# Reordered setup phase of a conditioned-LoRA kernel: input loads split across queues and semaphores, weight transposes moved ahead of the low-rank product, finer waits before the main products

A Trainium2 kernel in raw Bass, reviewed for correctness before it was run.

## The reference

~~~python
import numpy as np
import jax
import jax.numpy as jnp
def _softmax(x, axis=-1):
    return jax.nn.softmax(x, axis=axis)
def _gelu(x):
    return jax.nn.gelu(x, approximate=True)
def _silu(x):
    return jax.nn.silu(x)
def _sigmoid(x):
    return jax.nn.sigmoid(x)
def _layernorm(x, axis=-1, eps=1e-05):
    m = jnp.mean(x, axis=axis, keepdims=True)
    v = jnp.var(x, axis=axis, keepdims=True)
    return (x - m) / jnp.sqrt(v + eps)
def _scatter_add(tgt, idx, src, axis=0):
    return tgt.at[idx].add(src)
def _segment_sum(src, seg, n):
    return jax.ops.segment_sum(src, seg, n)
kernel_name = 'mk_cond_resid_d2_seqx_r8_f5f0dd'
def setup_inputs(seed: int=0):
    np.random.seed(seed)
    _w = jnp.asarray
    def _rec_inputs():
        import jax
        import jax.numpy as jnp
        _rk = jax.random.key(seed)
        x = -7.109e-05 + 0.9999 * jax.random.normal(jax.random.fold_in(_rk, 1), (64, 32, 512), jnp.float32)
        _lenS = 32 - jax.random.randint(jax.random.fold_in(_rk, 7), (64,), 0, max(1, 32 // 4) + 1, jnp.int32)
        _lenS2 = 32 - jax.random.randint(jax.random.fold_in(_rk, 8), (64,), 0, max(1, 32 // 4) + 1, jnp.int32)
        itok_B_0_15 = jax.random.randint(jax.random.fold_in(_rk, 11), (64,), 0, 16, jnp.int32)
        itok_B_0_2 = jax.random.randint(jax.random.fold_in(_rk, 12), (64,), 0, 3, jnp.int32)
        return (x, itok_B_0_15, itok_B_0_2)
    x, itok_B_0_15, itok_B_0_2 = _rec_inputs()
    def _L0_cond_setup():
        import jax, jax.numpy as jnp
        import numpy as np
        NUM_CONDITIONS = 16
        IN_CH = 32
        OUT_CH = 32
        B = 64
        T = 512
        key = jax.random.key(seed)
        k_x, k_w, k_c = jax.random.split(key, 3)
        x = jax.random.normal(k_x, (B, IN_CH, T), dtype=jnp.float32)
        bound = float(np.sqrt(6.0 / IN_CH))
        weights = jax.random.uniform(k_w, (NUM_CONDITIONS, IN_CH, OUT_CH), dtype=jnp.float32, minval=-bound, maxval=bound)
        condition = jax.random.randint(k_c, (B,), 0, NUM_CONDITIONS, dtype=jnp.int64)
        return {'x': x, 'weights': weights, 'condition': condition}
    _L0_cond_all = _L0_cond_setup()
    _L0_cond_in = {k: v for k, v in _L0_cond_all.items() if k in ('weights',)}
    del _L0_cond_all
    def _L1_cond_setup():
        import jax, jax.numpy as jnp
        import numpy as np
        B, S, D_IN, D_OUT = (4, 256, 512, 512)
        R, NUM_LABELERS = (32, 5)
        LORA_SCALING = 16 / 32
        key = jax.random.key(seed)
        k1, k2, k3, k4, k5 = jax.random.split(key, 5)
        x = jax.random.normal(k1, (B, S, D_IN), dtype=jnp.float32)
        labeler_index = jax.random.randint(k2, (B,), 0, NUM_LABELERS, dtype=jnp.int64)
        W = jax.random.normal(k3, (D_OUT, D_IN), dtype=jnp.float32) * 0.02
        lora_A = jax.random.normal(k4, (NUM_LABELERS, D_IN, R), dtype=jnp.float32) * 0.02
        lora_B_w = jax.random.normal(k5, (D_OUT, R), dtype=jnp.float32) * 0.02
        return {'x': x, 'labeler_index': labeler_index, 'W': W, 'lora_A': lora_A, 'lora_B_w': lora_B_w}
    _L1_cond_all = _L1_cond_setup()
    _L1_cond_in = {k: v for k, v in _L1_cond_all.items() if k in ('W', 'lora_A', 'lora_B_w')}
    del _L1_cond_all
    return {'x': x, 'itok_B_0_15': itok_B_0_15, 'itok_B_0_2': itok_B_0_2, 'L0_cond_weights': _L0_cond_in['weights'], 'L1_cond_W': _L1_cond_in['W'], 'L1_cond_lora_A': _L1_cond_in['lora_A'], 'L1_cond_lora_B_w': _L1_cond_in['lora_B_w']}
def reference(x, itok_B_0_15, itok_B_0_2, L0_cond_weights, L1_cond_W, L1_cond_lora_A, L1_cond_lora_B_w):
    import jax
    import jax.numpy as jnp
    def _L0_cond_ref(x, weights, condition):
        import jax, jax.numpy as jnp
        import numpy as np
        NUM_CONDITIONS = 16
        IN_CH = 32
        OUT_CH = 32
        B = 64
        T = 512
        W = weights[condition]
        return jnp.einsum('bct,bcd->bdt', x, W)
    def _L1_cond_ref(x, labeler_index, W, lora_A, lora_B_w):
        import jax, jax.numpy as jnp
        import numpy as np
        B, S, D_IN, D_OUT = (4, 256, 512, 512)
        R, NUM_LABELERS = (32, 5)
        LORA_SCALING = 16 / 32
        base = jnp.einsum('bsi,oi->bso', x, W)
        labelers_A = lora_A[labeler_index]
        low = jnp.einsum('bsi,bir->bsr', x, labelers_A)
        delta = jnp.einsum('bsr,or->bso', low, lora_B_w) * LORA_SCALING
        return base + delta
    x = x + _L0_cond_ref(x, L0_cond_weights, itok_B_0_15)
    x = x + _L1_cond_ref(x, itok_B_0_2, L1_cond_W, L1_cond_lora_A, L1_cond_lora_B_w)
    return x
_drawn_inputs = setup_inputs
def setup_inputs(seed=0):
    import zlib
    import numpy as np
    out = dict(_drawn_inputs(seed))
    spreads = {}
    factors = {}
    for name, (base, spread) in spreads.items():
        noise = np.random.default_rng([zlib.crc32(name.encode()), seed]).standard_normal(out[name].shape)
        drawn = base * np.exp(spread * noise) if base else spread * noise
        out[name] = jnp.asarray(drawn.astype(out[name].dtype))
    for name, factor in factors.items():
        out[name] = (out[name] * factor).astype(out[name].dtype)
    return out
~~~

## The kernel before

This version passed the check below.

~~~python
from contextlib import ExitStack
import concourse.bass as bass
from concourse import mybir
F32 = mybir.dt.float32
F32R = mybir.dt.float32r
I32 = mybir.dt.int32
ALU = mybir.AluOpType
COPY = mybir.ActivationFunctionType.Copy
P = 128
def conditioned_lora_kernel(nc, x, cond, label, W0, W, A, Bw, out):
    B, S, T = x.shape
    NL, _, R = A.shape
    O = W.shape[0]
    BT = P // S
    TILES = B // BT
    PAIRS = TILES // 2
    C = T // P
    OC = O // P
    Q = P // R
    ROWS = 2 * P
    LOOPS = PAIRS // 2 - 1
    assert S == R == 32 and NL == Q + 1 and T == O == 512
    x_pair = x.rearrange("(k u b) s t -> k (b s) u t", u=2, b=BT)
    out_pair = out.rearrange("(k u b) s t -> k (b s) u t", u=2, b=BT)
    out_tile = out.rearrange("(k b) s t -> k (b s) t", b=BT)
    W0_rows = W0.rearrange("n c d -> (n c) d")
    with ExitStack() as ctx:
        def sb(name, shape, dt=F32):
            return ctx.enter_context(nc.sbuf_tensor(name, shape, dt))
        def ps(name, shape):
            return ctx.enter_context(nc.psum_tensor(name, shape, F32))
        def sem(name):
            return ctx.enter_context(nc.semaphore(name))
        ident = sb("ident", [P, P])
        fold_id = sb("fold_id", [P, R])
        fold_r = sb("fold_r", [P, Q, R], F32R)
        block = sb("block", [P, BT])
        p_num = sb("p_num", [P, 1])
        group = sb("group", [P, 1])
        row_of = sb("row_of", [P, 1])
        cond_b = sb("cond_b", [P, B], I32)
        label_b = sb("label_b", [P, B], I32)
        w0_row = sb("w0_row", [P, TILES], I32)
        keep = sb("keep", [P, B])
        w_sb = sb("w_sb", [P, OC, T])
        a_sb = sb("a_sb", [P, NL, C, R])
        bw_sb = sb("bw_sb", [P, OC, R])
        bw_rep = sb("bw_rep", [P, OC, Q, R])
        a0_rep = sb("a0_rep", [P, C, Q, R])
        a_diff = sb("a_diff", [P, C, Q, R])
        ad_hi = sb("ad_hi", [P, C, Q, R], F32R)
        ad_lo = sb("ad_lo", [P, C, Q, R], F32R)
        b_stack = sb("b_stack", [P, O], F32R)
        a0_stack = sb("a0_stack", [P, T], F32R)
        m_hi = sb("m_hi", [P, C, O], F32R)
        m_lo = sb("m_lo", [P, C, O], F32R)
        w0_sel = sb("w0_sel", [P, TILES, S])
        x_sb = sb("x_sb", [P, 2, 2, T])
        mix = sb("mix", [P, 2, S])
        diag = sb("diag", [P, 2, 2, BT, S])
        x1_hi = sb("x1_hi", [P, 2, C, ROWS], F32R)
        x1_lo = sb("x1_lo", [P, 2, C, ROWS], F32R)
        kept = sb("kept", [P, ROWS])
        kept_hi = sb("kept_hi", [P, ROWS], F32R)
        kept_lo = sb("kept_lo", [P, ROWS], F32R)
        low_stack = sb("low_stack", [P, ROWS], F32R)
        y_sb = sb("y_sb", [P, TILES, O])
        p_mix = [ps(f"p_mix{i}", [P, C, P]) for i in range(2)]
        p_y = [ps(f"p_y{i}", [P, O]) for i in range(4)]
        p_low = ps("p_low", [P, O])
        p_fold = ps("p_fold", [P, O])
        s_index_in = sem("s_index_in")
        s_bw_in = sem("s_bw_in")
        s_a_in = sem("s_a_in")
        s_w_in = [sem(f"s_w_in{i}") for i in range(OC)]
        s_x_in = [sem(f"s_x_in{i}") for i in range(2)]
        s_w0_in = [sem(f"s_w0_in{i}") for i in range(3)]
        s_y_out = sem("s_y_out")
        s_pool = sem("s_pool")
        s_dve = sem("s_dve")
        s_group = sem("s_group")
        s_w0_row = sem("s_w0_row")
        s_rep = sem("s_rep")
        s_diag = sem("s_diag")
        s_adiff = sem("s_adiff")
        s_adhi = sem("s_adhi")
        s_adlo = sem("s_adlo")
        s_bT = sem("s_bT")
        s_aT = sem("s_aT")
        s_bhi = sem("s_bhi")
        s_ahi = sem("s_ahi")
        s_stacks = sem("s_stacks")
        s_m = sem("s_m")
        s_mlo = sem("s_mlo")
        s_bd = sem("s_bd")
        s_mixed = sem("s_mixed")
        s_x1hi = sem("s_x1hi")
        s_x1lo = sem("s_x1lo")
        s_low = sem("s_low")
        s_low_read = sem("s_low_read")
        s_kepthi = sem("s_kepthi")
        s_keptlo = sem("s_keptlo")
        s_fold = sem("s_fold")
        s_foldhi = sem("s_foldhi")
        s_stack = sem("s_stack")
        s_y = sem("s_y")
        s_y_copied = sem("s_y_copied")
        s_last = sem("s_last")
        blk = ctx.enter_context(nc.Block())
        @blk.sync
        def _(sp):
            sp.dma_start(cond_b[:], cond.partition_broadcast(P)).then_inc(s_index_in, 16)
            sp.dma_start(label_b[:], label.partition_broadcast(P)).then_inc(s_index_in, 16)
            sp.dma_start(x_sb[:, 0], x_pair[0]).then_inc(s_x_in[0], 16)
            sp.dma_start(a_sb[:], A.rearrange("l (c p) r -> p l c r", p=P)).then_inc(s_a_in, 16)
            sp.dma_start(x_sb[:, 1], x_pair[1]).then_inc(s_x_in[1], 16)
            def load(p, slot):
                sp.wait_ge(s_mixed, 2 * p - 2)
                sp.dma_start(x_sb[:, slot], x_pair[p]).then_inc(s_x_in[slot], 16)
            def store(p):
                sp.wait_ge(s_y_copied, C + 2 * p + 2)
                sp.dma_start(out_pair[p], y_sb[:, bass.ds(2 * p, 2)]).then_inc(s_y_out, 16)
            with sp.Fori(0, LOOPS) as g:
                for slot in range(2):
                    load(2 * g + slot + 2, slot)
                    store(2 * g + slot)
            store(PAIRS - 2)
            sp.wait_ge(s_y_copied, C + TILES - 1)
            sp.dma_start(out_tile[TILES - 2], y_sb[:, TILES - 2]).then_inc(s_y_out, 16)
            sp.wait_ge(s_last, 1)
            sp.dma_start(out_tile[TILES - 1], y_sb[:, TILES - 1]).then_inc(s_y_out, 16)
            sp.wait_ge(s_y_out, 16 * (PAIRS + 1))
        @blk.gpsimd
        def _(pool):
            nc.gpsimd.iota(p_num[:], pattern=[[0, 1]], base=0, channel_multiplier=1,
                           allow_small_or_imprecise_dtypes=True).then_inc(s_pool, 1)
            pool.wait_ge(s_pool, 1)
            nc.gpsimd.memset(ident[:], 0.0).then_inc(s_pool, 1)
            pool.wait_ge(s_pool, 2)
            nc.gpsimd.affine_select(out=ident[:], in_=ident[:], compare_op=ALU.not_equal, fill=1.0, base=0,
                                    pattern=[[-1, P]], channel_multiplier=1).then_inc(s_pool, 1)
            pool.wait_ge(s_pool, 3)
            nc.gpsimd.memset(fold_id[:], 0.0).then_inc(s_pool, 1)
            for j in range(Q):
                pool.wait_ge(s_pool, 4 + j)
                nc.gpsimd.affine_select(out=fold_id[:], in_=fold_id[:], compare_op=ALU.not_equal, fill=1.0,
                                        base=-R * j, pattern=[[-1, R]], channel_multiplier=1).then_inc(s_pool, 1)
            pool.wait_ge(s_w0_row, BT)
            for t in range(TILES):
                nc.gpsimd.indirect_dma_start(
                    out=w0_sel[:, t, :], out_offset=None, in_=W0_rows,
                    in_offset=bass.IndirectOffsetOnAxis(ap=w0_row[:, t:t + 1], axis=0),
                ).then_inc(s_w0_in[min(t // 2, 2)], 16)
        @blk.scalar
        def _(act):
            act.dma_start(bw_sb[:], Bw.rearrange("(o p) r -> p o r", p=P)).then_inc(s_bw_in, 16)
            for o in range(OC):
                act.dma_start(w_sb[:, o], W[P * o:P * (o + 1), :]).then_inc(s_w_in[o], 16)
            def split_x1(t, slot, u):
                act.wait_ge(s_mixed, t + 1)
                nc.scalar.activation(x1_hi[:, slot, :, P * u:P * (u + 1)], p_mix[u][:], COPY).then_inc(s_x1hi, 1)
            act.wait_ge(s_bT, 1)
            nc.scalar.activation(b_stack[:], p_low[:], COPY).then_inc(s_bhi, 1)
            act.wait_ge(s_aT, 1)
            nc.scalar.activation(a0_stack[:], p_fold[:], COPY).then_inc(s_ahi, 1)
            act.wait_ge(s_adiff, 1)
            nc.scalar.activation(ad_hi[:], a_diff[:], COPY).then_inc(s_adhi, 1)
            for u in range(2):
                split_x1(u, 0, u)
            for c in range(C):
                act.wait_ge(s_m, c + 1)
                nc.scalar.activation(m_hi[:, c], p_y[c][:], COPY).then_inc(s_y_copied, 1)
            def pair(p, slot, mixes):
                act.wait_ge(s_low_read, p + 2)
                nc.scalar.activation(kept_hi[:], kept[:], COPY).then_inc(s_kepthi, 1)
                for u in range(2):
                    if mixes:
                        split_x1(2 * p + 2 + u, 1 - slot, u)
                    if u == 0:
                        act.wait_ge(s_fold, p + 1)
                        nc.scalar.activation(low_stack[:], p_fold[:, 0:ROWS], COPY).then_inc(s_foldhi, 1)
                for u in range(2 if mixes else 1):
                    act.wait_ge(s_y, 2 * p + u + 1)
                    nc.scalar.activation(y_sb[:, bass.ds(2 * p + u, 1)],
                                         p_y[2 * slot + u][:].unsqueeze(1), COPY).then_inc(s_y_copied, 1)
            with act.Fori(0, LOOPS) as g:
                for slot in range(2):
                    pair(2 * g + slot, slot, True)
            pair(PAIRS - 2, 0, True)
            pair(PAIRS - 1, 1, False)
        @blk.vector
        def _(dve):
            chain = [0]
            def then_wait(ins):
                chain[0] += 1
                ins.then_inc(s_dve, 1)
                dve.wait_ge(s_dve, chain[0])
            def split_x1(t, slot, u):
                dve.wait_ge(s_x1hi, t + 1)
                cols = slice(P * u, P * (u + 1))
                nc.vector.tensor_tensor(x1_lo[:, slot, :, cols], p_mix[u][:], x1_hi[:, slot, :, cols].bitcast(F32),
                                        ALU.subtract).then_inc(s_x1lo, 1)
            def block_diagonal(w0, slot, link):
                link(nc.vector.tensor_tensor(mix[:], w0, fold_id[:].unsqueeze(1).broadcast_to([P, 2, S]), ALU.add))
                nc.vector.tensor_tensor(diag[:, slot], mix[:].unsqueeze(2).broadcast_to([P, 2, BT, S]),
                                        block[:].unsqueeze(1).unsqueeze(3).broadcast_to([P, 2, BT, S]),
                                        ALU.mult).then_inc(s_bd, 1)
            for j in range(BT):
                nc.vector.memset(group[R * j:R * (j + 1)], float(j)).then_inc(s_group, 1)
            nc.vector.memset(block[:], 0.0).then_inc(s_group, 1)
            dve.wait_ge(s_group, BT + 1)
            for j in range(BT):
                nc.vector.memset(block[R * j:R * (j + 1), j:j + 1], 1.0).then_inc(s_group, 1)
            dve.wait_ge(s_pool, 1)
            then_wait(nc.vector.scalar_tensor_tensor(row_of[:], group[:], -float(R), p_num[:], ALU.mult, ALU.add))
            dve.wait_ge(s_index_in, 32)
            cond_v = cond_b[:].rearrange("p (k b) -> p b k", b=BT)
            for j in range(BT):
                quad = slice(R * j, R * (j + 1))
                nc.vector.tensor_scalar(w0_row[quad], cond_v[quad, j], float(S), row_of[quad, 0:1],
                                        ALU.mult, ALU.add).then_inc(s_w0_row, 1)
            nc.vector.tensor_scalar(keep[:], label_b[:], -1.0, group[:, 0:1], ALU.add,
                                    ALU.is_equal).then_inc(s_group, 1)
            dve.wait_ge(s_bw_in, 16)
            nc.vector.tensor_scalar(bw_rep[:], bw_sb[:].unsqueeze(2).broadcast_to([P, OC, Q, R]), 0.5, None,
                                    ALU.mult).then_inc(s_rep, 1)
            dve.wait_ge(s_a_in, 16)
            nc.vector.tensor_copy(a0_rep[:], a_sb[:, 0].unsqueeze(2).broadcast_to([P, C, Q, R])).then_inc(s_rep, 1)
            nc.vector.tensor_tensor(a_diff[:], a_sb[:, 1:NL].rearrange("p l c r -> p c l r"),
                                    a_sb[:, 0].unsqueeze(2).broadcast_to([P, C, Q, R]),
                                    ALU.subtract).then_inc(s_adiff, 1)
            dve.wait_ge(s_bhi, 1)
            for j, done in ((1, s_stacks), (3, s_low_read)):
                quad = slice(R * j, R * (j + 1))
                nc.vector.tensor_tensor(b_stack[quad], p_low[quad], b_stack[quad].bitcast(F32),
                                        ALU.subtract).then_inc(done, 1)
            dve.wait_ge(s_pool, 4 + Q)
            nc.vector.tensor_copy(fold_r[:], fold_id[:].unsqueeze(1).broadcast_to([P, Q, R])).then_inc(s_group, 1)
            dve.wait_ge(s_group, 2 * BT + 3)
            dve.wait_ge(s_ahi, 1)
            nc.vector.tensor_tensor(a0_stack[P // 2:P], p_fold[P // 2:P], a0_stack[P // 2:P].bitcast(F32),
                                    ALU.subtract).then_inc(s_stacks, 1)
            for o in range(OC):
                dve.wait_ge(s_w_in[o], 16)
                w_diag = w_sb[:, o, P * o:P * (o + 1)]
                nc.vector.tensor_tensor(w_diag, w_diag, ident[:], ALU.add).then_inc(s_diag, 1)
            dve.wait_ge(s_w0_in[0], 32)
            block_diagonal(w0_sel[:, 0:2], 0, then_wait)
            dve.wait_ge(s_adhi, 1)
            nc.vector.tensor_tensor(ad_lo[:], a_diff[:], ad_hi[:].bitcast(F32), ALU.subtract).then_inc(s_adlo, 1)
            for u in range(2):
                split_x1(u, 0, u)
            for c in range(C):
                dve.wait_ge(s_y_copied, c + 1)
                nc.vector.tensor_tensor(m_lo[:, c], p_y[c][:], m_hi[:, c].bitcast(F32),
                                        ALU.subtract).then_inc(s_mlo, 1)
            dve.wait_ge(s_w0_in[1], 32)
            block_diagonal(w0_sel[:, 2:4], 1, then_wait)
            before_loop = chain[0]
            def pair(p, slot, mixes, splits):
                dve.wait_ge(s_low, p + 1)
                labels = keep[:, bass.ds(2 * BT * p, 2 * BT)].unsqueeze(2).broadcast_to([P, 2 * BT, S])
                nc.vector.tensor_tensor(kept[:].rearrange("p (b s) -> p b s", s=S),
                                        p_low[:, 0:ROWS].rearrange("p (b s) -> p b s", s=S),
                                        labels, ALU.mult).then_inc(s_low_read, 1)
                dve.wait_ge(s_kepthi, p + 1)
                nc.vector.tensor_tensor(kept_lo[:], kept[:], kept_hi[:].bitcast(F32),
                                        ALU.subtract).then_inc(s_keptlo, 1)
                if mixes:
                    split_x1(2 * p + 2, 1 - slot, 0)
                dve.wait_ge(s_foldhi, p + 1)
                nc.vector.tensor_tensor(low_stack[P // 2:P], p_fold[P // 2:P, 0:ROWS],
                                        low_stack[P // 2:P].bitcast(F32), ALU.subtract).then_inc(s_stack, 1)
                if mixes:
                    split_x1(2 * p + 3, 1 - slot, 1)
                if splits:
                    dve.wait_ge(s_w0_in[2], 16 * (TILES - 4))
                    step = [0]
                    def link(ins):
                        step[0] += 1
                        ins.then_inc(s_dve, 1)
                        dve.wait_ge(s_dve, before_loop + p + step[0])
                    block_diagonal(w0_sel[:, bass.ds(2 * p + 4, 2)], slot, link)
            with dve.Fori(0, LOOPS) as g:
                for slot in range(2):
                    pair(2 * g + slot, slot, True, True)
            pair(PAIRS - 2, 0, True, False)
            pair(PAIRS - 1, 1, False, False)
            dve.wait_ge(s_y, TILES)
            nc.vector.tensor_copy(y_sb[:, TILES - 1], p_y[3][:]).then_inc(s_last, 1)
        @blk.tensor
        def _(pe):
            mm = nc.tensor.matmul
            def mix_tile(slot, u):
                for c in range(C):
                    last = mm(p_mix[u][:, c], x_sb[:, slot, u, P * c:P * (c + 1)], diag[:, slot, u],
                              start=(c == 0), stop=(c == C - 1))
                last.then_inc(s_mixed, 1)
            def low_pair(slot):
                for c in range(C):
                    mm(p_low[:, 0:ROWS], ad_hi[:, c], x1_hi[:, slot, c], start=(c == 0), stop=False)
                    mm(p_low[:, 0:ROWS], ad_hi[:, c], x1_lo[:, slot, c], start=False, stop=False)
                    last = mm(p_low[:, 0:ROWS], ad_lo[:, c], x1_hi[:, slot, c], start=False, stop=(c == C - 1))
                last.then_inc(s_low, 1)
            def main_tile(slot, u):
                y = p_y[2 * slot + u]
                rows = slice(P * u, P * (u + 1))
                for c in range(C):
                    mm(y[:], x1_hi[:, slot, c, rows], m_hi[:, c], start=(c == 0), stop=False)
                    mm(y[:], x1_hi[:, slot, c, rows], m_lo[:, c], start=False, stop=False)
                    mm(y[:], x1_lo[:, slot, c, rows], m_hi[:, c], start=False, stop=False)
            def fold_pair():
                mm(p_fold[:, 0:ROWS], fold_r[:], kept_hi[:], start=True, stop=False)
                mm(p_fold[:, 0:ROWS], fold_r[:], kept_lo[:], start=False, stop=True).then_inc(s_fold, 1)
            def delta_tile(slot, u):
                mm(p_y[2 * slot + u][:], low_stack[:, P * u:P * (u + 1)], b_stack[:],
                   start=False, stop=True).then_inc(s_y, 1)
            pe.wait_ge(s_pool, 3)
            pe.wait_ge(s_rep, 1)
            for o in range(OC):
                last = mm(p_low[:, P * o:P * (o + 1)], bw_rep[:, o], ident[:], start=(o == 0), stop=(o == OC - 1))
            last.then_inc(s_bT, 1)
            pe.wait_ge(s_rep, 2)
            for c in range(C):
                last = mm(p_fold[:, P * c:P * (c + 1)], a0_rep[:, c], ident[:], start=(c == 0), stop=(c == C - 1))
            last.then_inc(s_aT, 1)
            pe.wait_ge(s_stacks, 2)
            pe.wait_ge(s_low_read, 1)
            for c in range(C):
                mm(p_y[c][:], a0_stack[:, P * c:P * (c + 1)], b_stack[:], start=True, stop=False)
            for o in range(OC):
                pe.wait_ge(s_diag, o + 1)
                for c in range(C):
                    last = mm(p_y[c][:, P * o:P * (o + 1)], w_sb[:, o, P * c:P * (c + 1)], ident[:],
                              start=False, stop=(o == OC - 1))
                    if o == OC - 1:
                        last.then_inc(s_m, 1)
            pe.wait_ge(s_bd, 1)
            pe.wait_ge(s_x_in[0], 16)
            mix_tile(0, 0)
            mix_tile(0, 1)
            pe.wait_ge(s_adlo, 1)
            pe.wait_ge(s_mlo, C)
            def pair(p, slot, before, landed=None):
                mixes = landed is not None
                pe.wait_ge(s_x1lo, 2 * p + 2)
                pe.wait_ge(s_low_read, p + 1)
                low_pair(slot)
                if mixes:
                    pe.wait_ge(s_bd, p + 2)
                    pe.wait_ge(s_x_in[1 - slot], 16 * landed)
                    mix_tile(1 - slot, 0)
                pe.wait_ge(s_y_copied, C + 2 * before)
                main_tile(slot, 0)
                pe.wait_ge(s_keptlo, p + 1)
                fold_pair()
                if mixes:
                    mix_tile(1 - slot, 1)
                main_tile(slot, 1)
                pe.wait_ge(s_stack, p + 1)
                delta_tile(slot, 0)
                delta_tile(slot, 1)
            with pe.Fori(0, LOOPS) as g:
                for slot in range(2):
                    pair(2 * g + slot, slot, 2 * g, g + 1 + slot)
            pair(PAIRS - 2, 0, PAIRS - 2, PAIRS // 2)
            pair(PAIRS - 1, 1, PAIRS - 2)
_INS = ["x", "itok_B_0_15", "itok_B_0_2", "L0_cond_weights", "L1_cond_W", "L1_cond_lora_A", "L1_cond_lora_B_w"]
def kernel(**inputs):
    import numpy as np
    import concourse.bacc as bacc
    from concourse.bass_utils import run_bass_kernel_spmd
    nc = bacc.Bacc("TRN2", target_bir_lowering=False, num_devices=1)
    arrays, args = {}, []
    for name in _INS:
        a = np.ascontiguousarray(inputs[name])
        arrays[f"in_{name}"] = a
        args.append(nc.dram_tensor(f"in_{name}", a.shape, mybir.dt.from_np(a.dtype), kind="ExternalInput").ap())
    shape = inputs["x"].shape
    out = nc.dram_tensor("out_0", shape, F32, kind="ExternalOutput").ap()
    conditioned_lora_kernel(nc, *args, out)
    r = run_bass_kernel_spmd(nc, [arrays], core_ids=[0])
    return r.results[0]["out_0"]
~~~

## The change

The change shortens the prologue before the pipelined loop. The index, label and LoRA loads get their own semaphores, most of W moves to the SP queue, and each W block is given its identity and transposed as soon as it lands. The merged matrix is built in `p_y` with the W transposes first and the `a0_stack`/`b_stack` product last, so the first mix tiles and x1 splits can run in between. The main product then waits for `m_lo` chunk by chunk instead of for all four chunks at once.

~~~diff
--- before.py
+++ after.py
@@ -68,10 +68,12 @@
         p_mix = [ps(f"p_mix{i}", [P, C, P]) for i in range(2)]
         p_y = [ps(f"p_y{i}", [P, O]) for i in range(4)]
         p_low = ps("p_low", [P, O])
         p_fold = ps("p_fold", [P, O])
-        s_index_in = sem("s_index_in")
+        s_cond_in = sem("s_cond_in")
+        s_label_in = sem("s_label_in")
         s_bw_in = sem("s_bw_in")
+        s_a0_in = sem("s_a0_in")
         s_a_in = sem("s_a_in")
         s_w_in = [sem(f"s_w_in{i}") for i in range(OC)]
         s_x_in = [sem(f"s_x_in{i}") for i in range(2)]
         s_w0_in = [sem(f"s_w0_in{i}") for i in range(3)]
@@ -108,12 +110,17 @@
         s_last = sem("s_last")
         blk = ctx.enter_context(nc.Block())
         @blk.sync
         def _(sp):
-            sp.dma_start(cond_b[:], cond.partition_broadcast(P)).then_inc(s_index_in, 16)
-            sp.dma_start(label_b[:], label.partition_broadcast(P)).then_inc(s_index_in, 16)
+            A_v = A.rearrange("l (c p) r -> p l c r", p=P)
+            sp.dma_start(cond_b[:], cond.partition_broadcast(P)).then_inc(s_cond_in, 16)
+            for o in range(1, OC):
+                sp.dma_start(w_sb[:, o], W[P * o:P * (o + 1), :]).then_inc(s_w_in[o], 16)
+            sp.dma_start(a_sb[:, 0], A_v[:, 0]).then_inc(s_a0_in, 16)
             sp.dma_start(x_sb[:, 0], x_pair[0]).then_inc(s_x_in[0], 16)
-            sp.dma_start(a_sb[:], A.rearrange("l (c p) r -> p l c r", p=P)).then_inc(s_a_in, 16)
+            sp.dma_start(label_b[:], label.partition_broadcast(P)).then_inc(s_label_in, 16)
+            sp.dma_start(a_sb[:, 1:NL], A_v[:, 1:NL]).then_inc(s_a_in, 16)
+            sp.wait_ge(s_w0_in[0], 32)
             sp.dma_start(x_sb[:, 1], x_pair[1]).then_inc(s_x_in[1], 16)
             def load(p, slot):
                 sp.wait_ge(s_mixed, 2 * p - 2)
                 sp.dma_start(x_sb[:, slot], x_pair[p]).then_inc(s_x_in[slot], 16)
@@ -152,22 +159,21 @@
                     in_offset=bass.IndirectOffsetOnAxis(ap=w0_row[:, t:t + 1], axis=0),
                 ).then_inc(s_w0_in[min(t // 2, 2)], 16)
         @blk.scalar
         def _(act):
+            act.dma_start(w_sb[:, 0], W[0:P, :]).then_inc(s_w_in[0], 16)
             act.dma_start(bw_sb[:], Bw.rearrange("(o p) r -> p o r", p=P)).then_inc(s_bw_in, 16)
-            for o in range(OC):
-                act.dma_start(w_sb[:, o], W[P * o:P * (o + 1), :]).then_inc(s_w_in[o], 16)
             def split_x1(t, slot, u):
                 act.wait_ge(s_mixed, t + 1)
                 nc.scalar.activation(x1_hi[:, slot, :, P * u:P * (u + 1)], p_mix[u][:], COPY).then_inc(s_x1hi, 1)
             act.wait_ge(s_bT, 1)
             nc.scalar.activation(b_stack[:], p_low[:], COPY).then_inc(s_bhi, 1)
             act.wait_ge(s_aT, 1)
             nc.scalar.activation(a0_stack[:], p_fold[:], COPY).then_inc(s_ahi, 1)
+            for u in range(2):
+                split_x1(u, 0, u)
             act.wait_ge(s_adiff, 1)
             nc.scalar.activation(ad_hi[:], a_diff[:], COPY).then_inc(s_adhi, 1)
-            for u in range(2):
-                split_x1(u, 0, u)
             for c in range(C):
                 act.wait_ge(s_m, c + 1)
                 nc.scalar.activation(m_hi[:, c], p_y[c][:], COPY).then_inc(s_y_copied, 1)
             def pair(p, slot, mixes):
@@ -212,49 +218,56 @@
             for j in range(BT):
                 nc.vector.memset(block[R * j:R * (j + 1), j:j + 1], 1.0).then_inc(s_group, 1)
             dve.wait_ge(s_pool, 1)
             then_wait(nc.vector.scalar_tensor_tensor(row_of[:], group[:], -float(R), p_num[:], ALU.mult, ALU.add))
-            dve.wait_ge(s_index_in, 32)
+            dve.wait_ge(s_cond_in, 16)
             cond_v = cond_b[:].rearrange("p (k b) -> p b k", b=BT)
             for j in range(BT):
                 quad = slice(R * j, R * (j + 1))
                 nc.vector.tensor_scalar(w0_row[quad], cond_v[quad, j], float(S), row_of[quad, 0:1],
                                         ALU.mult, ALU.add).then_inc(s_w0_row, 1)
-            nc.vector.tensor_scalar(keep[:], label_b[:], -1.0, group[:, 0:1], ALU.add,
-                                    ALU.is_equal).then_inc(s_group, 1)
+            def add_identity(o):
+                dve.wait_ge(s_w_in[o], 16)
+                w_diag = w_sb[:, o, P * o:P * (o + 1)]
+                nc.vector.tensor_tensor(w_diag, w_diag, ident[:], ALU.add).then_inc(s_diag, 1)
+            dve.wait_ge(s_pool, 4 + Q)
+            add_identity(0)
             dve.wait_ge(s_bw_in, 16)
             nc.vector.tensor_scalar(bw_rep[:], bw_sb[:].unsqueeze(2).broadcast_to([P, OC, Q, R]), 0.5, None,
                                     ALU.mult).then_inc(s_rep, 1)
-            dve.wait_ge(s_a_in, 16)
-            nc.vector.tensor_copy(a0_rep[:], a_sb[:, 0].unsqueeze(2).broadcast_to([P, C, Q, R])).then_inc(s_rep, 1)
-            nc.vector.tensor_tensor(a_diff[:], a_sb[:, 1:NL].rearrange("p l c r -> p c l r"),
-                                    a_sb[:, 0].unsqueeze(2).broadcast_to([P, C, Q, R]),
-                                    ALU.subtract).then_inc(s_adiff, 1)
+            add_identity(1)
+            nc.vector.tensor_copy(fold_r[:], fold_id[:].unsqueeze(1).broadcast_to([P, Q, R])).then_inc(s_group, 1)
+            add_identity(2)
             dve.wait_ge(s_bhi, 1)
             for j, done in ((1, s_stacks), (3, s_low_read)):
                 quad = slice(R * j, R * (j + 1))
                 nc.vector.tensor_tensor(b_stack[quad], p_low[quad], b_stack[quad].bitcast(F32),
                                         ALU.subtract).then_inc(done, 1)
-            dve.wait_ge(s_pool, 4 + Q)
-            nc.vector.tensor_copy(fold_r[:], fold_id[:].unsqueeze(1).broadcast_to([P, Q, R])).then_inc(s_group, 1)
-            dve.wait_ge(s_group, 2 * BT + 3)
+            add_identity(3)
+            dve.wait_ge(s_a0_in, 16)
+            nc.vector.tensor_copy(a0_rep[:], a_sb[:, 0].unsqueeze(2).broadcast_to([P, C, Q, R])).then_inc(s_rep, 1)
+            dve.wait_ge(s_group, 2 * BT + 2)
+            dve.wait_ge(s_w0_in[0], 32)
+            block_diagonal(w0_sel[:, 0:2], 0, then_wait)
             dve.wait_ge(s_ahi, 1)
             nc.vector.tensor_tensor(a0_stack[P // 2:P], p_fold[P // 2:P], a0_stack[P // 2:P].bitcast(F32),
                                     ALU.subtract).then_inc(s_stacks, 1)
-            for o in range(OC):
-                dve.wait_ge(s_w_in[o], 16)
-                w_diag = w_sb[:, o, P * o:P * (o + 1)]
-                nc.vector.tensor_tensor(w_diag, w_diag, ident[:], ALU.add).then_inc(s_diag, 1)
-            dve.wait_ge(s_w0_in[0], 32)
-            block_diagonal(w0_sel[:, 0:2], 0, then_wait)
+            dve.wait_ge(s_a_in, 16)
+            nc.vector.tensor_tensor(a_diff[:], a_sb[:, 1:NL].rearrange("p l c r -> p c l r"),
+                                    a_sb[:, 0].unsqueeze(2).broadcast_to([P, C, Q, R]),
+                                    ALU.subtract).then_inc(s_adiff, 1)
+            dve.wait_ge(s_label_in, 16)
+            nc.vector.tensor_scalar(keep[:], label_b[:], -1.0, group[:, 0:1], ALU.add,
+                                    ALU.is_equal).then_inc(s_group, 1)
+            for u in range(2):
+                split_x1(u, 0, u)
             dve.wait_ge(s_adhi, 1)
             nc.vector.tensor_tensor(ad_lo[:], a_diff[:], ad_hi[:].bitcast(F32), ALU.subtract).then_inc(s_adlo, 1)
-            for u in range(2):
-                split_x1(u, 0, u)
             for c in range(C):
                 dve.wait_ge(s_y_copied, c + 1)
                 nc.vector.tensor_tensor(m_lo[:, c], p_y[c][:], m_hi[:, c].bitcast(F32),
                                         ALU.subtract).then_inc(s_mlo, 1)
+            dve.wait_ge(s_group, 2 * BT + 3)
             dve.wait_ge(s_w0_in[1], 32)
             block_diagonal(w0_sel[:, 2:4], 1, then_wait)
             before_loop = chain[0]
             def pair(p, slot, mixes, splits):
@@ -305,8 +318,9 @@
             def main_tile(slot, u):
                 y = p_y[2 * slot + u]
                 rows = slice(P * u, P * (u + 1))
                 for c in range(C):
+                    pe.wait_ge(s_mlo, c + 1 if slot == u == 0 else C)
                     mm(y[:], x1_hi[:, slot, c, rows], m_hi[:, c], start=(c == 0), stop=False)
                     mm(y[:], x1_hi[:, slot, c, rows], m_lo[:, c], start=False, stop=False)
                     mm(y[:], x1_lo[:, slot, c, rows], m_hi[:, c], start=False, stop=False)
             def fold_pair():
@@ -314,34 +328,34 @@
                 mm(p_fold[:, 0:ROWS], fold_r[:], kept_lo[:], start=False, stop=True).then_inc(s_fold, 1)
             def delta_tile(slot, u):
                 mm(p_y[2 * slot + u][:], low_stack[:, P * u:P * (u + 1)], b_stack[:],
                    start=False, stop=True).then_inc(s_y, 1)
+            def transpose_w(o):
+                pe.wait_ge(s_diag, o + 1)
+                for c in range(C):
+                    mm(p_y[c][:, P * o:P * (o + 1)], w_sb[:, o, P * c:P * (c + 1)], ident[:],
+                       start=(o == 0), stop=False)
             pe.wait_ge(s_pool, 3)
+            transpose_w(0)
             pe.wait_ge(s_rep, 1)
             for o in range(OC):
                 last = mm(p_low[:, P * o:P * (o + 1)], bw_rep[:, o], ident[:], start=(o == 0), stop=(o == OC - 1))
             last.then_inc(s_bT, 1)
+            for o in range(1, OC):
+                transpose_w(o)
             pe.wait_ge(s_rep, 2)
             for c in range(C):
                 last = mm(p_fold[:, P * c:P * (c + 1)], a0_rep[:, c], ident[:], start=(c == 0), stop=(c == C - 1))
             last.then_inc(s_aT, 1)
-            pe.wait_ge(s_stacks, 2)
-            pe.wait_ge(s_low_read, 1)
-            for c in range(C):
-                mm(p_y[c][:], a0_stack[:, P * c:P * (c + 1)], b_stack[:], start=True, stop=False)
-            for o in range(OC):
-                pe.wait_ge(s_diag, o + 1)
-                for c in range(C):
-                    last = mm(p_y[c][:, P * o:P * (o + 1)], w_sb[:, o, P * c:P * (c + 1)], ident[:],
-                              start=False, stop=(o == OC - 1))
-                    if o == OC - 1:
-                        last.then_inc(s_m, 1)
             pe.wait_ge(s_bd, 1)
             pe.wait_ge(s_x_in[0], 16)
             mix_tile(0, 0)
             mix_tile(0, 1)
+            pe.wait_ge(s_stacks, 2)
+            pe.wait_ge(s_low_read, 1)
+            for c in range(C):
+                mm(p_y[c][:], a0_stack[:, P * c:P * (c + 1)], b_stack[:], start=False, stop=True).then_inc(s_m, 1)
             pe.wait_ge(s_adlo, 1)
-            pe.wait_ge(s_mlo, C)
             def pair(p, slot, before, landed=None):
                 mixes = landed is not None
                 pe.wait_ge(s_x1lo, 2 * p + 2)
                 pe.wait_ge(s_low_read, p + 1)
~~~

## The check

The check is the build for the chip, then a run in the instruction-level simulator with its race detector on. The run must end, and the outputs must be finite and agree with the reference within bounds. The ways it can end:

A. it passes
B. a data race: two accesses to the same memory (SBUF, PSUM or DRAM) that nothing orders, a PSUM bank conflict among them
C. a semaphore race: a wait that different increments can meet, or an increment or clear that is not ordered with a wait and can change what the wait sees
D. deadlock or hang: instructions wait on each other for ever, whether the build finds the cycle, the simulator stops, or the run times out
E. NaN or inf turns up in an output or on the way
F. wrong values: finite, but they differ from the reference by more than the check allows
G. a read of memory that was never written or still holds another tile's data, or an access out of bounds
H. the build refuses the kernel: no space, an operand or instruction that the hardware rules do not allow, or a check of the builder such as low-precision accumulation
I. the chip stops the program with an error

## The review, before the run

Sizes: BT=4, TILES=16, PAIRS=8, C=OC=Q=4, LOOPS=3.

**PSUM accumulation in `p_y` (least trusted place).**
- The group now opens with `start=(o == 0)` on columns 0:128 only. Blocks o=1..3 follow with start False, and the 512-column product comes last with `start=False, stop=True`.
- By the Trainium skill's PSUM page, the opening matmul clears the written-bits of the whole bank. Blocks 1..3 therefore find clear bits and overwrite, and the last product finds every bit set and adds.
- Each `p_y[c]` is its own 2 KiB bank, and the eight banks are exactly used. The matmuls run in between go to `p_low`, `p_fold` and `p_mix`, so no other start clears these bits.
- `p_low` used the same partial-column opening in the passing version.
- The sum is still W^T + I + A0·B, only reordered.

**`p_y` readers and reuse.**
- `s_m` reaches c+1 when bank c is finished. ACT copies bank c after that, and DVE subtracts after `s_y_copied` c+1.
- The first `main_tile(0, 0)` overwrites `p_y[0]` after `s_y_copied` ≥ 4 and `s_mlo` ≥ 1, so both readers of that bank are done.
- It reads `m_lo[:, c]` after `s_mlo` ≥ c+1. Every tile with another `slot` or `u` waits for C.
- PE also waits for `s_bd` ≥ 2 first, which DVE signals after all `m_lo` work.
- `s_mlo` stays at 4 on later trips, so the constant waits pass.

**Other PSUM banks.**
- `p_low`: ACT reads after `s_bT`, and DVE reads after `s_bhi`. PE rewrites after `s_stacks` 2 and `s_low_read` 1.
- `p_fold`: `s_aT`, `s_ahi` and `s_stacks` order it before `fold_pair`.
- `p_mix`: the first reuse waits for `s_x1lo` ≥ 2.

**`s_group` counts.** The group and block memsets give 9. `fold_r` now comes before `keep`, so it makes 10 and matches `2 * BT + 2`. `keep` makes 11 and matches `2 * BT + 3`, before any pair reads it. All increments come from DVE in order.

**Loads.**
- `cond_b`, `label_b`, `a_sb[:, 0]` and `a_sb[:, 1:NL]` each have a semaphore of their own at 16.
- `a_diff` needs both A pieces, and DVE has waited for both.
- `A_v[:, 0]` is [128, 4, 32], matching its destination; the rest is [128, 4, 4, 32] on both sides.
- Each `w_sb[:, o]` keeps its own `s_w_in[o]`. PE reads it after `s_diag` ≥ o+1, which DVE raises only after that load.

**DVE hazards on its own results.**
- `ident` and `fold_id` are covered by `s_pool` ≥ 8, which now precedes `add_identity(0)`.
- `ad_lo` reads `a_diff` after `s_adhi`, which follows `s_adiff`.
- The second write of `mix` is ordered after the first `diag` through `s_bd`, PE, `s_mixed`, ACT and `s_x1hi`.
- The `s_dve` chain is still 3 before the loop, so `before_loop + p + step[0]` is unchanged.

**Deadlock.**
- DVE waits for `s_bhi`, which needs `s_diag` 1 and `s_rep` 1; both are already signalled. `add_identity(3)` follows and frees PE's last transpose.
- `s_ahi` needs `s_rep` 2 and all four `s_diag`, which come earlier in DVE order.
- `s_x1hi` needs `s_bd` 1, signalled before DVE waits for `s_ahi`.
- ACT's `ad_hi` follows the splits and needs `s_adiff`, which DVE signals before its own splits.
- SP's new `s_w0_in[0]` wait depends on cond, `w0_row` and the gathers, none of which needs a later SP load.

**Uninitialised reads and build.** `fold_r` is complete before `fold_pair`, through the observed `s_group` ≥ 10 and then `s_keptlo`. No tile is added, and semaphores grow by two to about 45. Operand shapes and dtypes of the matmuls are unchanged.

**Numerics.** The hi/lo splits are untouched; only the order of fp32 additions in M changes.

Chances: A 91%, B 3%, C 1%, D 1%, E 1%, F 1%, G 1%, H 1%, I 0%.

Forecast: A.

## The result

The version passed the check.

## Which parts matter

Each of these was run through the same check:

- the change without its part at lines 237 to 257 (from `dve.wait_ge(s_pool, 4 + Q)`) of the kernel before: failed with a data race ("RaceCondition: Single-core race (core 0) / WRITE(fold_r) without proper synchronization with prior op WRITE(fold_r) which is DVE instruction #18, but this WRITE is only synchronized with DVE instructions through #16. / Prior Instruction I-362 : DVE TensorCopy out=[dt.float32r@fold_r_set:[[128, 128], [1, 128]]] in=[dt.float32@fold_id_set:[[32, 128], [0, 4], [1, 32]]]  update:S[s_group]++1")

## Why

The version passed, so the orderings below were sufficient in the simulated run. The broken variants named as slips were not run, except the one left-out part at the end.

**Order of accumulation in `p_y`.** The group now opens on 128 columns, with `start=(o == 0), stop=False`. It closes with a 512-column product at `start=False, stop=True`. The Trainium skill's PSUM page says an opening matmul clears the written-bits of the whole bank, so blocks 1 to 3 overwrite and the last product adds everywhere. A start on every block would clear the earlier blocks' bits, and the last product would then replace their columns. The old `start=True` left on the last product would discard W and the identity.

**PE against DVE.** In code order DVE waits `dve.wait_ge(s_bhi, 1)` after `add_identity(2)` and before `add_identity(3)`. PE runs `transpose_w(0)`, then the `bw_rep` products that lead to `s_bhi`, and only then `transpose_w(o)` for o=1..3. Had all four transposes come before those products, PE would wait for `s_diag` 4 while DVE waited for `s_bhi`, and neither could go on.

**First mix before M is finished.** DVE signals `s_bd` 1 before it waits for `s_ahi`. PE signals `s_aT` before it waits for `s_bd`. ACT does its two splits before `ad_hi`. DVE raises `s_adiff` before its own splits. Taken together, these waits form no cycle.

**`m_lo` and reuse of `p_y[0]`.** The wait `pe.wait_ge(s_mlo, c + 1 if slot == u == 0 else C)` covers each chunk and DVE's read of the bank. `s_y_copied` at 4 covers ACT's reads. The finer wait is not the only guard: PE first waits for `s_bd` 2, which DVE raises after all four `m_lo` writes. By the code, too small an index there would probably be masked; one that asked for more than 4 would never be met.

**Split load semaphores.** DVE now waits for cond alone, at 16. On the old `s_index_in`, shared with the label load, a wait of 16 could be met by increments of either load. Separate `s_cond_in`, `s_label_in`, `s_a0_in` and `s_a_in` rule that out.

**`s_group`.** The nine memsets and then `fold_r` make 10, which is `2 * BT + 2`. `keep` makes 11, which is `2 * BT + 3`.

**The left-out part.** With the old text restored from `dve.wait_ge(s_pool, 4 + Q)`, `fold_r` is written twice: once after `add_identity(1)` and once in the old place. DVE instructions count out from 1 as five memsets of `group` and `block`, four column memsets, `row_of`, four `w0_row`, `add_identity(0)`, `bw_rep` (16), `add_identity(1)` (17) and `fold_r` (18). The tool reports the second write as ordered only through 16. That fits the chain `bw_rep` → `s_rep` → PE → `s_bT` → ACT → `s_bhi` → DVE. So the detector follows order through other engines, and it does not accept program order on DVE for these two writes of `fold_r`. The passing version writes `fold_r` once.

**Not settled.** The mixed variant also lacks the new places of `a0_rep`, `a_diff` and `keep`, and the race was reported first. It does not test the new accumulation order or the `s_mlo` waits. No run shows whether the prologue became shorter.

## On a chip

The pass does not show that the chip keeps the `p_y` sums when a 128-column matmul opens a 512-column group; the Trainium skill's PSUM page supports this with trn2 measurements of the whole-bank clear. Nothing shown covers the chip's accuracy for the hi/lo float32r products or measures what moving these loads between the SP and ACT queues does to this kernel.

## The review in hindsight

The forecast was right. The deciding step was the `p_y` analysis: "Blocks 1..3 therefore find clear bits and overwrite, and the last product finds every bit set and adds." For the overwriting blocks it was backed by the same partial-column opening on `p_low` in the version that had already passed; `p_low` has no full-width add after its blocks, so it says nothing about the last product.

The deadlock section checked the new interleaving in code order, including that `add_identity(3)` sits after the `s_bhi` wait. The review also saw that `s_bd` 2 already follows all `m_lo` work, which closed the finer `s_mlo` wait twice over.

On `fold_r` it checked the semaphore count and PE's read. It did not state that the old copy must be gone, which is the condition the left-out run turned on. The diff shows the old line removed, so the conclusion was unaffected.

## What to carry to other kernels

When setup instructions are moved, check that each tile's old write is really gone. Program order on one engine did not count for the second write here, so check that an earlier wait, directly or through other engines, covers the first write; counting instructions shows how far such a wait reaches. When an accumulation that opens with a start is reordered, check that the start is on the matmul that now runs first in the bank and that no later one of the group repeats it, even if the first covers only some columns. The clear reaches only the 32-partition quadrants that the first matmul writes, so check too that these include the partitions of the later ones.
